# A change to a kernel

A Trainium2 kernel in Tile. Each change is traced through the code before it is run; then its result is given, and at the end why.

## The reference

~~~python
import numpy as np
import jax
import jax.numpy as jnp
def _softmax(x, axis=-1):
    return jax.nn.softmax(x, axis=axis)
def _gelu(x):
    return jax.nn.gelu(x, approximate=True)
def _silu(x):
    return jax.nn.silu(x)
def _sigmoid(x):
    return jax.nn.sigmoid(x)
def _layernorm(x, axis=-1, eps=1e-05):
    m = jnp.mean(x, axis=axis, keepdims=True)
    v = jnp.var(x, axis=axis, keepdims=True)
    return (x - m) / jnp.sqrt(v + eps)
def _scatter_add(tgt, idx, src, axis=0):
    return tgt.at[idx].add(src)
def _segment_sum(src, seg, n):
    return jax.ops.segment_sum(src, seg, n)
kernel_name = 'mk_adaln_ffn_d1_seqx_r2_4aee00'
def setup_inputs(seed: int=0):
    np.random.seed(seed)
    _w = jnp.asarray
    def _rec_inputs():
        import jax
        import jax.numpy as jnp
        _rk = jax.random.key(seed)
        x = -0.000125 + 0.9999 * jax.random.normal(jax.random.fold_in(_rk, 1), (4, 1024, 1024), jnp.float32)
        _lenS = 1024 - jax.random.randint(jax.random.fold_in(_rk, 7), (4,), 0, max(1, 1024 // 4) + 1, jnp.int32)
        _lenS2 = 1024 - jax.random.randint(jax.random.fold_in(_rk, 8), (4,), 0, max(1, 1024 // 4) + 1, jnp.int32)
        fside_BxSxS_0 = -1.52775e-05 + 0.999936 * jax.random.normal(jax.random.fold_in(_rk, 11), (4, 1024, 1024), jnp.float32)
        cond_512 = -5.03954e-05 + 1.00559 * jax.random.normal(jax.random.fold_in(_rk, 12), (4, 256), jnp.float32)
        return (x, fside_BxSxS_0, cond_512)
    x, fside_BxSxS_0, cond_512 = _rec_inputs()
    def _L0_cond_setup():
        import jax, jax.numpy as jnp
        from jax import lax
        import numpy as np
        B, T, C, TD = (8, 1024, 1024, 256)
        def _bi_wkv(r, k, v, w, u, time_emb):
            tf = jax.nn.sigmoid(jnp.sum(time_emb, axis=-1))[:, None, None]
            decay = jnp.exp(-jnp.exp(w.astype(jnp.float32)))[None, :] * (0.5 + 0.5 * tf[:, :, 0])
            kf = k.astype(jnp.float32)
            vf = v.astype(jnp.float32)
            ek = jnp.exp(jnp.minimum(kf, 30.0))
            ekv = ek * vf
            def step(carry, x):
                a, b = carry
                ekv_t, ek_t = x
                a = a * decay + ekv_t
                b = b * decay + ek_t
                return ((a, b), (a, b))
            ekv_t = jnp.swapaxes(ekv, 0, 1)
            ek_t = jnp.swapaxes(ek, 0, 1)
            init = (jnp.zeros_like(decay), jnp.zeros_like(decay))
            _, (nf, df) = lax.scan(step, init, (ekv_t, ek_t))
            _, (nb, db) = lax.scan(step, init, (ekv_t, ek_t), reverse=True)
            nf = jnp.swapaxes(nf, 0, 1)
            df = jnp.swapaxes(df, 0, 1)
            nb = jnp.swapaxes(nb, 0, 1)
            db = jnp.swapaxes(db, 0, 1)
            euk = jnp.exp(jnp.minimum(u.astype(jnp.float32)[None, None, :] + kf, 30.0))
            num = nf + nb - ekv + euk * vf
            den = df + db - ek + euk
            base = jax.nn.sigmoid(r.astype(jnp.float32)) * (num / jnp.maximum(den, 1e-08))
            out = base * (0.8 + 0.2 * tf)
            return out.astype(r.dtype)
        key = jax.random.key(seed)
        ks = jax.random.split(key, 6)
        return {'r': jax.random.normal(ks[0], (B, T, C), dtype=jnp.float32), 'k': jax.random.normal(ks[1], (B, T, C), dtype=jnp.float32), 'v': jax.random.normal(ks[2], (B, T, C), dtype=jnp.float32), 'w': jax.random.normal(ks[3], (C,), dtype=jnp.float32), 'u': jax.random.normal(ks[4], (C,), dtype=jnp.float32), 'time_emb': jax.random.normal(ks[5], (B, TD), dtype=jnp.float32)}
    _L0_cond_all = _L0_cond_setup()
    _L0_cond_in = {k: v for k, v in _L0_cond_all.items() if k in ('w', 'u')}
    del _L0_cond_all
    def _L0_ffn_setup():
        import jax, jax.numpy as jnp
        import numpy as np
        B, L, D = (4, 2048, 1024)
        DF = 4 * D
        CAPACITY_RATIO = 0.5
        key = jax.random.key(seed)
        ks = jax.random.split(key, 4)
        s = 0.02
        return {'x': jax.random.normal(ks[0], (B, L, D), dtype=jnp.float32), 'w_r': jax.random.normal(ks[1], (D,), dtype=jnp.float32) * s, 'b_r': jnp.zeros((), dtype=jnp.float32), 'w1': jax.random.normal(ks[2], (D, DF), dtype=jnp.float32) * s, 'b1': jnp.zeros((DF,), dtype=jnp.float32), 'w2': jax.random.normal(ks[3], (DF, D), dtype=jnp.float32) * s, 'b2': jnp.zeros((D,), dtype=jnp.float32)}
    _L0_ffn_all = _L0_ffn_setup()
    _L0_ffn_in = {k: v for k, v in _L0_ffn_all.items() if k in ('w_r', 'b_r', 'w1', 'b1', 'w2', 'b2')}
    del _L0_ffn_all
    return {'x': x, 'fside_BxSxS_0': fside_BxSxS_0, 'cond_512': cond_512, 'L0_cond_w': _L0_cond_in['w'], 'L0_cond_u': _L0_cond_in['u'], 'L0_ffn_w_r': _L0_ffn_in['w_r'], 'L0_ffn_b_r': _L0_ffn_in['b_r'], 'L0_ffn_w1': _L0_ffn_in['w1'], 'L0_ffn_b1': _L0_ffn_in['b1'], 'L0_ffn_w2': _L0_ffn_in['w2'], 'L0_ffn_b2': _L0_ffn_in['b2']}
def reference(x, fside_BxSxS_0, cond_512, L0_cond_w, L0_cond_u, L0_ffn_w_r, L0_ffn_b_r, L0_ffn_w1, L0_ffn_b1, L0_ffn_w2, L0_ffn_b2):
    import jax
    import jax.numpy as jnp
    def _L0_cond_ref(r, k, v, w, u, time_emb):
        import jax, jax.numpy as jnp
        from jax import lax
        import numpy as np
        B, T, C, TD = (8, 1024, 1024, 256)
        def _bi_wkv(r, k, v, w, u, time_emb):
            tf = jax.nn.sigmoid(jnp.sum(time_emb, axis=-1))[:, None, None]
            decay = jnp.exp(-jnp.exp(w.astype(jnp.float32)))[None, :] * (0.5 + 0.5 * tf[:, :, 0])
            kf = k.astype(jnp.float32)
            vf = v.astype(jnp.float32)
            ek = jnp.exp(jnp.minimum(kf, 30.0))
            ekv = ek * vf
            def step(carry, x):
                a, b = carry
                ekv_t, ek_t = x
                a = a * decay + ekv_t
                b = b * decay + ek_t
                return ((a, b), (a, b))
            ekv_t = jnp.swapaxes(ekv, 0, 1)
            ek_t = jnp.swapaxes(ek, 0, 1)
            init = (jnp.zeros_like(decay), jnp.zeros_like(decay))
            _, (nf, df) = lax.scan(step, init, (ekv_t, ek_t))
            _, (nb, db) = lax.scan(step, init, (ekv_t, ek_t), reverse=True)
            nf = jnp.swapaxes(nf, 0, 1)
            df = jnp.swapaxes(df, 0, 1)
            nb = jnp.swapaxes(nb, 0, 1)
            db = jnp.swapaxes(db, 0, 1)
            euk = jnp.exp(jnp.minimum(u.astype(jnp.float32)[None, None, :] + kf, 30.0))
            num = nf + nb - ekv + euk * vf
            den = df + db - ek + euk
            base = jax.nn.sigmoid(r.astype(jnp.float32)) * (num / jnp.maximum(den, 1e-08))
            out = base * (0.8 + 0.2 * tf)
            return out.astype(r.dtype)
        return _bi_wkv(r, k, v, w, u, time_emb)
    def _L0_ffn_ref(x, w_r, b_r, w1, b1, w2, b2):
        import jax, jax.numpy as jnp
        import numpy as np
        B, L, D = (4, 2048, 1024)
        DF = 4 * D
        CAPACITY_RATIO = 0.5
        b, l, d = x.shape
        k = int(l * CAPACITY_RATIO)
        scores = jnp.einsum('bld,d->bl', x, w_r) + b_r
        _, idx = jax.lax.top_k(scores, k)
        x_sel = jnp.take_along_axis(x, idx[:, :, None], axis=1)
        h = jax.nn.gelu(jnp.einsum('bkd,df->bkf', x_sel, w1) + b1)
        out_sel = jnp.einsum('bkf,fd->bkd', h, w2) + b2
        batch_ix = jnp.arange(b)[:, None]
        out = jnp.zeros_like(x).at[batch_ix, idx].set(out_sel)
        return out
    x = x + _L0_ffn_ref(_L0_cond_ref(x, fside_BxSxS_0, fside_BxSxS_0, L0_cond_w, L0_cond_u, cond_512), L0_ffn_w_r, L0_ffn_b_r, L0_ffn_w1, L0_ffn_b1, L0_ffn_w2, L0_ffn_b2)
    return x
_drawn_inputs = setup_inputs
def setup_inputs(seed=0):
    import zlib
    import numpy as np
    out = dict(_drawn_inputs(seed))
    spreads = {'L0_ffn_b1': (0.0, 0.1), 'L0_ffn_b2': (0.0, 0.1)}
    factors = {}
    for name, (base, spread) in spreads.items():
        noise = np.random.default_rng([zlib.crc32(name.encode()), seed]).standard_normal(out[name].shape)
        drawn = base * np.exp(spread * noise) if base else spread * noise
        out[name] = jnp.asarray(drawn.astype(out[name].dtype))
    for name, factor in factors.items():
        out[name] = (out[name] * factor).astype(out[name].dtype)
    return out
~~~

## The kernel

This version passes the check below. Parts that the changes do not touch are left out, as marked.

~~~python
from contextlib import ExitStack
from itertools import chain
import numpy as np
import concourse.bass as bass
import concourse.tile as tile
from concourse import bass_isa, mybir
from concourse.masks import make_identity
from concourse._compat import with_exitstack
F32 = mybir.dt.float32
F16 = mybir.dt.float16
BF16 = mybir.dt.bfloat16
I32 = mybir.dt.int32
AF = mybir.ActivationFunctionType
ALU = mybir.AluOpType
AX = mybir.AxisListType
PSUM = bass.MemoryType.PSUM
DRAM = bass.MemoryType.DRAM
B, T, C, F, TD = 4, 1024, 1024, 4096, 256
K = T // 2
P = 128
NT = T // P
NC = C // P
NF = F // P
NS = K // P
G = 2
FG = NF // G
FAST, FAST1 = 2, 3
SEVEN = (1, 2, 6, 7, 5, 4, 3)
NP = FG // 2
E30 = float(np.exp(np.float32(30.0)))
@with_exitstack
def adaln_ffn(ctx, tc, x, f, cond, cw, cu, w_r, b_r, w1, b1, w2, b2, out):
    nc = tc.nc
    V, A, PE, PL, SP = nc.vector, nc.scalar, nc.tensor, nc.gpsimd, nc.sync
    const = ctx.enter_context(tc.tile_pool(name="const", bufs=1))
    sm = ctx.enter_context(tc.tile_pool(name="sm", bufs=2))
    dram = ctx.enter_context(tc.tile_pool(name="dram", bufs=1, space=DRAM))
    wpool = ctx.enter_context(tc.tile_pool(name="wpool", bufs=4))
    early = ExitStack()
    rawp = early.enter_context(tc.tile_pool(name="rawp", bufs=3, side="right"))
    first = ExitStack()
    pp1 = first.enter_context(tc.tile_pool(name="pp1", bufs=1))
    pp2 = first.enter_context(tc.tile_pool(name="pp2", bufs=2))
    pq = first.enter_context(tc.tile_pool(name="pq", bufs=1, space=PSUM))
    x_rows = x.rearrange("b t c -> (b t) c")
    out_rows = out.rearrange("b t c -> (b t) c")
    yscr = [dram.tile([T, C], F32, name=f"yscr{b}") for b in range(B)]
    w1s = [dram.tile([P, 4096], F16, name=f"w1s{i}") for i in range(16)]
    w2s = [dram.tile([P, 4096], F16, name=f"w2s{i}") for i in range(16)]
    w1t = [dram.tile([P, 4096], F16, name=f"w1t{i}") for i in range(16)]
    w2t = [dram.tile([P, 4096], F16, name=f"w2t{i}") for i in range(16)]
    ident = const.tile([P, P], F32, name="ident")
    make_identity(nc, ident)
    ones = const.tile([P, P], F32, name="ones")
    PL.memset(ones, 1.0)
    iota = const.tile([P, K], F16, name="iota")
    PL.iota(iota, pattern=[[1, K]], base=0, channel_multiplier=0, allow_small_or_imprecise_dtypes=True)
    tok = const.tile([P, NT], F16, name="tok")
    PL.iota(tok, pattern=[[P, NT]], base=0, channel_multiplier=1, allow_small_or_imprecise_dtypes=True)
    after = const.tile([P, T], mybir.dt.int8, name="after")
# ... lines 61 to 64 left out
    behind = const.tile([P, NT], F32, name="behind")
    PL.iota(behind, pattern=[[-P, NT]], base=T - 1, channel_multiplier=-1, allow_small_or_imprecise_dtypes=True)
    one = const.tile([P, 1], F16, name="one")
    PL.memset(one, 1.0)
    ngd = const.tile([P, 2], F32, name="ngd")
    PL.memset(ngd[:, 0:1], -1e-8)
    PL.memset(ngd[:, 1:2], 1e-8)
    junk_a = const.tile([P, T], BF16, name="junk_a")
    junk_v = const.tile([P, K], BF16, name="junk_v")
    cols = const.tile([P, NF + 2 * NC], F32, name="cols")
# ... lines 75 to 77 left out
    small = pp1.tile([NF + 2 * NC, P], F32, name="small")
    cnd = pp1.tile([P, B * TD // P], F32, name="cnd")
    own = const.tile([P, B], F32, name="own")
    wr_b = const.tile([P, C], F32, name="wr_b")
    b2_b = const.tile([P, C], F32, name="b2_b")
    br_b = const.tile([P, 1], F32, name="br_b")
    def small_inputs():
        A.dma_start(out=small[0:NF, :], in_=b1.rearrange("(a p) -> a p", p=P))
        A.dma_start(out=small[NF : NF + NC, :], in_=cw.rearrange("(a p) -> a p", p=P))
        A.dma_start(out=small[NF + NC : NF + 2 * NC, :], in_=cu.rearrange("(a p) -> a p", p=P))
        A.dma_start(out=cnd, in_=cond.rearrange("b (q t) -> (b q) t", t=B * TD // P))
        PL.affine_select(own, ones[:, 0:B], pattern=[[-P // B, B]], compare_op=ALU.is_ge, fill=0.0, base=0, channel_multiplier=1)
        PL.affine_select(own, own, pattern=[[P // B, B]], compare_op=ALU.is_gt, fill=0.0, base=P // B, channel_multiplier=-1)
    def wide_inputs():
        SP.dma_start(out=wr_b, in_=w_r.rearrange("(o c) -> o c", o=1).to_broadcast([P, C]))
        SP.dma_start(out=br_b, in_=b_r.rearrange("(o c) -> o c", o=1).to_broadcast([P, 1]))
    def step(gen):
        return next(gen, "end") if gen is not None else "end"
    def pow2_scale(dst, src, name, room=0):
        t = sm.tile([P, 1], I32, name=f"pw_t{name}", tag="pw_t")
        e = sm.tile([P, 2], I32, name=f"pw_e{name}", tag="pw_e")
        V.tensor_scalar(t, src.bitcast(I32), 23, None, ALU.logical_shift_right)
        V.tensor_scalar(t, t, 1, None, ALU.add)
        V.tensor_scalar(t, t, 1, None, ALU.logical_shift_right)
        V.tensor_scalar(e[:, 0:1], t, -1, 205 - room, ALU.mult, ALU.add)
        V.tensor_scalar(e[:, 1:2], t, 49 + room, None, ALU.add)
        V.tensor_scalar(dst.bitcast(I32), e, 23, None, ALU.logical_shift_left)
    def sum_all(dst, src):
        r = sm.tile([P, 1], F32, name="sa_r")
        V.tensor_reduce(r, src, AX.X, ALU.add)
        ps = pm.tile([P, 1], F32, name="sa_ps", tag="pm")
        PE.matmul(ps, ones, r, start=True, stop=True)
        V.tensor_copy(dst, ps)
    dec = const.tile([P, B, NC], F32, name="dec")
    gain = const.tile([P, B, NC], F32, name="gain")
    start = const.tile([P, B, NC], F32, name="start")
    ngc = const.tile([P, B], F32, name="ngc")
    b1n = const.tile([P, 1], F32, name="b1n")
    sums = []
    def first_sums():
        r = sm.tile([P, 2], F32, name="sa_r2", bufs=1)
        for i, (_, src) in enumerate(sums):
            V.tensor_reduce(r[:, i : i + 1], src, AX.X, ALU.add)
        yield
        ps = pq.tile([P, 2], F32, name="sa_ps2", tag="kps0")
        PE.matmul(ps, ones, r, start=True, stop=True)
        for i, (dst, _) in enumerate(sums):
            V.tensor_copy(dst, ps[:, i : i + 1])
    def decays():
        psm = pq.tile([P, NF + 2 * NC], F32, name="psm", tag="num")
        PE.transpose(psm, small, ident[0 : NF + 2 * NC, 0 : NF + 2 * NC])
        V.tensor_copy(cols, psm)
        part = const.tile([P, 1], F32, name="part")
        V.tensor_reduce(part, cnd, AX.X, ALU.add)
        V.tensor_scalar(own, own, part, None, ALU.mult)
        dw = const.tile([P, NC], F32, name="dw")
# ... lines 134 to 136 left out
        csum = pq.tile([P, B], F32, name="csum", tag="den", bufs=2)
        PE.matmul(csum, ones, own, start=True, stop=True)
        tf = const.tile([P, B], F32, name="tf")
        A.activation(tf, csum, AF.Tanh, scale=0.5)
        dsc = const.tile([P, B], F32, name="dsc")
        V.tensor_scalar(dsc, tf, 0.25, 0.75, ALU.mult, ALU.add)
        for b in range(B):
            V.tensor_scalar(dec[:, b, :], dw, dsc[:, b : b + 1], None, ALU.mult)
            if b == 0:
                yield
        V.tensor_scalar(tf, tf, 0.5, 0.5, ALU.mult, ALU.add)
        V.tensor_scalar(ngc, tf, -0.1, -0.4, ALU.mult, ALU.add)
        b1s = sm.tile([P, 1], F32, name="b1s", bufs=1)
        A.activation(junk_a[:, 0:NF], b1c, AF.Square, accum_out=b1s)
        yield
        sums.append((b1n, b1s))
    def gains():
        d, c = dec.rearrange("p b n -> p (b n)"), gain.rearrange("p b n -> p (b n)")
        dn = sm.tile([P, B * NC], F32, name="dn", bufs=1)
        V.tensor_scalar(dn, d, 1.0, -1.0, ALU.subtract, ALU.mult)
        V.scalar_tensor_tensor(c, d, 1.0, dn, ALU.add, ALU.mult)
        V.tensor_scalar(c, c, 2.0**-40, None, ALU.max)
        V.reciprocal(dn, c)
        V.tensor_tensor(start.rearrange("p b n -> p (b n)"), d, dn, ALU.mult)
    w1r = w1.rearrange("(kc p) (i c) -> i p kc c", p=P, c=2 * P)
    w2r = w2.rearrange("(i a p) (h c) -> h i p a c", p=P, a=4, h=2)
    frob = [[const.tile([P, 1], F32, name=f"frob{k}{g}") for g in range(G)] for k in range(2)]
    wsc = [[const.tile([P, 2], F32, name=f"wsc{k}{g}") for g in range(G)] for k in range(2)]
    NCH = 16 // G
    def wload(k, i, name, q=SP, pool=None):
        raw = (pool or rawp).tile([P, 2048], F32, name=f"{name}{k}_{i}", tag="big" if pool else "raw")
        if k == 0:
            q.dma_start(out=raw.rearrange("p (a c) -> p a c", a=8), in_=w1r[i])
        else:
            q.dma_start(out=raw.rearrange("p (a c) -> p a c", a=4), in_=w2r[i % 2, i // 2])
        return raw
    def weight_stats(k, g):
        st = const.tile([P, NCH], F32, name=f"st{k}{g}")
# ... lines 175 to 186 left out
        pow2_scale(wsc[k][g], frob[k][g], f"w{k}{g}", room=1)
    def pin(ins):
        tc.keep_in_program_order(ins)
    state = [dict() for _ in range(B)]
    def cond_tile(b, ct):
        st = state[b]
        if ct == 0:
            st["scp"] = sm.tile([P, NT, NC], F32, name="scp")
            st["sqp"] = sm.tile([P, NC], F32, name="sqp")
# ... lines 196 to 199 left out
        def load():
            v["fk"] = cp2.tile([P, NT, P], F32, name="fk", tag="fk")
            SP.dma_start(out=v["fk"], in_=f[b].rearrange("(n p) c -> p n c", p=P)[:, :, cs])
            v["xs"] = cp2.tile([P, NT, P], F32, name="xs", bufs=3)
            SP.dma_start(out=v["xs"], in_=x[b].rearrange("(n p) c -> p n c", p=P)[:, :, cs])
        def s0():
            v["kps"] = kps = pc.tile([P, T], F32, name="kps", tag="pc")
            for n in range(NT):
                PE.transpose(kps[:, n * P : (n + 1) * P], v["fk"][:, n, :], ident)
        def exps():
            v["ek"] = cp1.tile([P, T], F32, name="ek")
            v["eu"] = cp1.tile([P, T], F32, name="eu")
            pin(A.activation(v["ek"], v["kps"], AF.Exp))
            pin(A.activation(v["eu"], v["kps"], AF.Exp, bias=uc[:, ct : ct + 1]))
        def s1():
            V.tensor_scalar(v["ek"], v["ek"], E30, gain[:, b, ct : ct + 1], ALU.min, ALU.mult)
            v["ekv"] = cp1.tile([P, T], F32, name="ekv")
            V.tensor_tensor(v["ekv"], v["ek"], v["kps"], ALU.mult)
            v["euv"] = cp1.tile([P, T], F32, name="euv")
            V.scalar_tensor_tensor(v["euv"], v["eu"], E30, v["kps"], ALU.min, ALU.mult)
            SP.dma_start(out=out[b].rearrange("(n p) c -> p n c", p=P)[:, :, cs], in_=v["xs"])
        def fore(to, src):
            v[to] = z = cp1.tile([P, T], F32, name=to)
            V.tensor_tensor_scan(z, db_, v[src], 0.0, ALU.mult, ALU.add)
            v["z" + to] = z0 = sm.tile([P, 1], F32, name="z0", bufs=4)
            V.tensor_scalar(z0, z[:, T - 1 : T], start[:, b, ct : ct + 1], None, ALU.mult)
        def back(to):
            z = v[to]
            V.tensor_tensor_scan(z[:, ::-1], db_, z[:, ::-1], v["z" + to], ALU.mult, ALU.add)
        def s2():
            fore("df", "ek")
            fore("nf", "ekv")
        def s3():
            back("nf")
        def s4():
            back("df")
            df = v["df"]
            V.scalar_tensor_tensor(df, v["eu"], E30, df, ALU.min, ALU.add)
        def relu():
            v["r0"] = r0 = cp1.tile([P, T], F32, name="r0")
            pin(A.activation(r0, v["df"], AF.Relu, bias=ngd[:, 0:1]))
        def ln():
            pin(A.activation(v["r0"], v["r0"], AF.Ln, bias=ngd[:, 1:2]))
        def recip():
            r0 = v["r0"]
            pin(A.activation(r0, r0, AF.Exp, scale=-1.0))
        def s4b():
            V.tensor_tensor(v["nf"], v["nf"], v["euv"], ALU.add)
        def s5():
            df, nf, r0 = v["df"], v["nf"], v["r0"]
            V.scalar_tensor_tensor(df, df, 1e-8, r0, ALU.max, ALU.mult)
            V.scalar_tensor_tensor(nf, nf, ngc[:, b : b + 1], r0, ALU.mult, ALU.mult)
            V.scalar_tensor_tensor(nf, df, 2.0, nf, ALU.subtract, ALU.mult)
        def s6():
            v["qps"] = qps = pc.tile([P, NT, P], F32, name="qps", tag="pc")
            for n in range(NT):
                PE.transpose(qps[:, n, :], v["nf"][:, n * P : (n + 1) * P], ident)
            v["y"] = cp1.tile([P, NT, P], F32, name="y")
            A.activation(v["y"], v["xs"], AF.Tanh, scale=0.5)
        def s7():
            y = v["y"]
            V.scalar_tensor_tensor(y, y, 1.0, v["qps"], ALU.add, ALU.mult)
            for n in range(NT):
                V.scalar_tensor_tensor(
                    junk_v[:, n % 4 * P : n % 4 * P + P], y[:, n, :], 1.0, wr_b[:, cs], ALU.mult, ALU.mult,
                    accum_out=st["scp"][:, n, ct : ct + 1],
                )
            A.activation(junk_a[:, 0:T], y.rearrange("p n c -> p (n c)"), AF.Square, accum_out=st["sqp"][:, ct : ct + 1])
        def s8():
            SP.dma_start(out=yscr[b].rearrange("(n p) c -> p n c", p=P)[:, :, cs], in_=v["y"])
        v.update(load=load, s0=s0, exps=exps, s1=s1, s2=s2, s3=s3, s4=s4, relu=relu, ln=ln, recip=recip, s4b=s4b, s5=s5, s6=s6, s7=s7, s8=s8)
        return v
    def cond_steps(b):
        tiles = [cond_tile(b, ct) for ct in range(NC)]
        def exps(t, nxt_):
            if nxt_:
                nxt_["s0"]()
            if t:
                t["relu"]()
            with tc.high_priority():
                pin(A.preload_act_table_set("natural_log_exp_and_others"))
                if t:
                    t["ln"]()
                if t:
                    t["recip"]()
                if nxt_:
                    nxt_["exps"]()
                pin(A.preload_act_table_set("gelu_apprx_tanh_and_others"))
        tiles[0]["load"]()
        exps(None, tiles[0])
# ... lines 290 to 317 left out
    def first_tile(ct):
# ... lines 319 to 324 left out
        def load():
            v["fk"] = pp2.tile([P, NT, P], F32, name="fk0")
            (A if ct == 1 else SP).dma_start(out=v["fk"], in_=f[b].rearrange("(n p) c -> p n c", p=P)[:, :, cs])
        def loadx():
            v["xs"] = pp2.tile([P, NT, P], F32, name="xs0", bufs=3)
            (A if ct < 2 else SP).dma_start(out=v["xs"], in_=x[b].rearrange("(n p) c -> p n c", p=P)[:, :, cs])
        def s0():
            v["kps"] = kps = pq.tile([P, T], F32, name="kps0")
            for n in range(NT):
                PE.transpose(kps[:, n * P : (n + 1) * P], v["fk"][:, n, :], ident)
            v["ek"] = pp2.tile([P, T], F32, name="ek0")
            A.activation(v["ek"], kps, AF.Exp)
            if ct == 0:
                V.tensor_scalar(v["ek"], v["ek"], E30, None, ALU.min)
        def s0b():
            v["eu"] = pp2.tile([P, T], F32, name="eu0")
            A.activation(v["eu"], v["kps"], AF.Exp, bias=uc[:, ct : ct + 1])
            v["y"] = pp2.tile([P, NT, P], F32, name="y0", bufs=4)
            A.activation(v["y"], v["xs"], AF.Tanh, scale=0.5)
            if ct > 1:
                PL.tensor_scalar(v["ek"], v["ek"], E30, None, ALU.min)
                PL.tensor_scalar(v["eu"], v["eu"], E30, None, ALU.min)
        def scan2(fw, bw, src):
            v[fw] = pp2.tile([P, T], F32, name=fw + "0")
            V.tensor_tensor_scan(v[fw], db_, v[src], 0.0, ALU.mult, ALU.add)
            v[bw] = pp2.tile([P, T + 1], F32, name=bw + "0")
            V.memset(v[bw][:, T : T + 1], 0.0)
            V.tensor_tensor_scan(v[bw][:, 0:T][:, ::-1], db_, v[src][:, ::-1], 0.0, ALU.mult, ALU.add)
        def sums(name, fw, bw, last):
            v[name] = ps = pq.tile([P, NT, P], F32, name=name, bufs=2 if name == "den" else 1)
            for n in range(NT):
                sl = slice(n * P, (n + 1) * P)
                PE.matmul(ps[:, n, :], v[fw][:, sl], ident, start=True, stop=False)
                PE.matmul(ps[:, n, :], v[bw][:, n * P + 1 : (n + 1) * P + 1], v["dg"], start=False, stop=False)
                PE.matmul(ps[:, n, :], v[last][:, sl], ident, start=False, stop=True)
        def s1():
            v["ekv"] = pp1.tile([P, T], F32, name="ekv0")
            if ct == 1:
                V.tensor_scalar(v["ek"], v["ek"], E30, None, ALU.min)
            V.tensor_tensor(v["ekv"], v["ek"], v["kps"], ALU.mult)
            if ct < 2:
                V.tensor_scalar(v["eu"], v["eu"], E30, None, ALU.min)
            v["euv"] = pp2.tile([P, T], F32, name="euv0")
            V.tensor_tensor(v["euv"], v["eu"], v["kps"], ALU.mult)
            SP.dma_start(out=out[b].rearrange("(n p) c -> p n c", p=P)[:, :, cs], in_=v["xs"])
        def s2():
            v["dg"] = dg = pp2.tile([P, P], F32, name="dg0")
            V.tensor_scalar(dg, ident, d, None, ALU.mult)
            scan2("df", "bb", "ek")
            scan2("nf", "nb", "ekv")
            sums("den", "df", "bb", "eu")
        def s2b():
            sums("num", "nf", "nb", "euv")
        def s3():
            v["r0"] = r0 = pp1.tile([P, NT, P], F32, name="r00")
            A.preload_act_table_set("natural_log_exp_and_others")
            A.activation(r0, v["den"], AF.Relu, bias=ngd[:, 0:1])
            A.activation(r0, r0, AF.Ln, bias=ngd[:, 1:2])
            A.activation(r0, r0, AF.Exp, scale=-1.0)
        def s4():
            r0 = v["r0"]
            v["e"] = e = pp1.tile([P, NT, P], F32, name="e0")
            V.scalar_tensor_tensor(e, v["den"], 1e-8, r0, ALU.max, ALU.mult)
        def s4b():
            r0, y, e = v["r0"], v["y"], v["e"]
            V.scalar_tensor_tensor(r0, v["num"], ngc[:, b : b + 1], r0, ALU.mult, ALU.mult)
            V.scalar_tensor_tensor(e, e, 2.0, r0, ALU.subtract, ALU.mult)
            V.scalar_tensor_tensor(y, y, 1.0, e, ALU.add, ALU.mult)
            SP.dma_start(out=yscr[b].rearrange("(n p) c -> p n c", p=P)[:, :, cs], in_=y)
        def s5():
            y = v["y"]
            for n in range(NT):
                V.scalar_tensor_tensor(
                    junk_v[:, n % 4 * P : n % 4 * P + P], y[:, n, :], 1.0, wr_b[:, cs], ALU.mult, ALU.mult,
                    accum_out=st["scp"][:, n, ct : ct + 1],
                )
            A.activation(junk_a[:, 0:T], y.rearrange("p n c -> p (n c)"), AF.Square, accum_out=st["sqp"][:, ct : ct + 1])
        v.update(load=load, loadx=loadx, s0=s0, s0b=s0b, s1=s1, s2=s2, s2b=s2b, s3=s3, s4=s4, s4b=s4b, s5=s5)
        return v
    def first_cond(extra, later):
        st = state[0]
        st["scp"] = sm.tile([P, NT, NC], F32, name="scp")
        st["sqp"] = sm.tile([P, NC], F32, name="sqp")
# ... lines 408 to 413 left out
        tiles[1]["loadx"]()
        step(later)
        tiles[0]["s0"]()
        step(later)
        tiles[0]["s0b"]()
        wide_inputs()
        for i in range(NC):
# ... lines 421 to 426 left out
            else:
                step(extra)
            if i + 1 < NC:
                tiles[i + 1]["s0"]()
                tiles[i + 1]["s0b"]()
            if i:
                tiles[i - 1]["s2b"]()
            if i < NC - 1:
                step(extra)
            tiles[i]["s2"]()
            if i == 0:
                step(later)
            if i:
                tiles[i - 1]["s4"]()
            if i > 1:
                tiles[i - 2]["s5"]()
            if i:
                tiles[i - 1]["s4b"]()
        step(extra)
        tiles[-1]["s3"]()
        tiles[-1]["s2b"]()
        tiles[-2]["s5"]()
        step(extra)
        step(later)
        both = first_sums()
        step(both)
        tiles[-1]["s4"]()
        step(both)
        tiles[-1]["s4b"]()
        tiles[-1]["s5"]()
        SP.dma_start(out=b2_b, in_=b2.rearrange("(o c) -> o c", o=1).to_broadcast([P, C]))
    def topk_steps(b):
        st = state[b]
        sc = sm.tile([P, NT], F32, name="sc")
        V.tensor_reduce(sc, st["scp"], AX.X, ALU.add)
        V.tensor_scalar(sc, sc, br_b, None, ALU.add)
        m = sm.tile([P, 1], F32, name="m")
        V.tensor_reduce(m, st["sqp"], AX.X, ALU.add)
        st["ma"] = ma = sm.tile([P, 1], F32, name="ma")
        PL.partition_all_reduce(ma, m, P, bass_isa.ReduceOp.max)
        sps = pc.tile([P, T], F32, name="sps", tag="pc")
        for n in range(NT):
            PE.transpose(sps[:, n * P : (n + 1) * P], sc[:, n : n + 1].to_broadcast([P, P]), ident)
        st["ysc"] = ysc = sm.tile([P, 2], F32, name="ysc")
        pow2_scale(ysc, ma, f"y{b}", room=2 if b >= FAST1 else 0)
        if b >= FAST1:
            bts = xp.tile([P, 4, T], F16, name="bts", tag="big")
            ysels = xp.tile([P, 2, C], F32, name="ysels", tag="big")
        yield
        rk = pm.tile([P, NT], F32, name="rk", tag="pm")
        won = sm.tile([P, NT], F32, name="won")
        for n in range(NT):
            lo = n * P
            bt = cp2.tile([P, T], F16, name="bt", bufs=3) if b < FAST1 else bts[:, n % 4, :]
# ... lines 481 to 492 left out
        rank = sm.tile([P, NT], F32, name="rank")
        V.tensor_tensor(rank, rk, won, ALU.add)
        ips = pm.tile([P, NS], F32, name="ips", tag="pm")
        for n in range(NT):
            if n % 2 == 0:
                hots = cp2.tile([P, T], F16, name="hots", tag="bt", bufs=3) if b < FAST1 else bts[:, n // 2, :]
            hot = hots[:, n % 2 * K : n % 2 * K + K]
            V.tensor_scalar(hot, iota, rank[:, n : n + 1], None, ALU.is_equal)
            for s in range(NS):
                PE.matmul(
                    ips[:, s : s + 1], hot[:, s * P : (s + 1) * P], tok[:, n : n + 1],
                    start=(n == 0 and s == 0), stop=(n == NT - 1 and s == NS - 1),
                )
        st["idx"] = idx = sm.tile([P, NS], I32, name="idx")
        V.tensor_copy(idx, ips)
        st["idg"] = idg = sm.tile([P, NS], I32, name="idg", bufs=3)
        V.tensor_scalar(idg, ips, float(b * T), None, ALU.add)
        ysel = [None] * NS
        def gather(s):
            if b == 0:
                ysel[s] = ffn.tile([P, C], F32, name=f"ysel{s}", tag=f"xb{s}")
            else:
                ysel[s] = cp2.tile([P, C], F32, name=f"ysel{s}", tag="fk") if b < FAST1 else ysels[:, s % 2, :]
            PL.indirect_dma_start(
                out=ysel[s], out_offset=None, in_=yscr[b],
                in_offset=bass.IndirectOffsetOnAxis(ap=idx[:, s : s + 1], axis=0),
                bounds_check=T - 1, oob_is_err=False,
            )
        ahead = NS if b == 0 else 2
        for s in range(ahead):
            gather(s)
        yield
        yield
        st["xT"] = xT = ffn.tile([P, NC, 2, K], F16, name="xT")
        if b >= FAST1:
            x32 = [xp.tile([P, 4, K], F32, name=f"x32{h}", tag="big") for h in range(2)]
            st["xS"] = xS = xp.tile([P, NC, 2, K], F16, name="xS", bufs=1)
        for s in range(NS):
            for h in range(2):
                ps = pm.tile([P, 4, P], F32, name="xps", tag="pm")
                for k in range(4):
                    kc = h * 4 + k
                    PE.transpose(ps[:, k, :], ysel[s][:, kc * P : (kc + 1) * P], ident)
                hi = xT[:, h * 4 : h * 4 + 4, 0, s * P : (s + 1) * P]
                lo = xT[:, h * 4 : h * 4 + 4, 1, s * P : (s + 1) * P]
                A.activation(hi, ps, AF.Copy, scale=st["ysc"][:, 0:1])
                V.scalar_tensor_tensor(lo, ps, st["ysc"][:, 0:1], hi, ALU.mult, ALU.subtract)
                if b >= FAST1:
                    A.activation(x32[h][:, :, s * P : (s + 1) * P], ps, AF.Copy)
            if s + ahead < NS:
                gather(s + ahead)
            yield
        if b >= FAST1:
            for h in range(2):
                a11, a21, a12, a22 = x32[h].rearrange("p (m a) (t c) -> a t p m c", a=2, t=2).rearrange("a t p m c -> (a t) p m c")
                left_sums(a22, a11, a21, a12, a11, a12, a21, a22)
                for q in range(2):
                    src = x32[h][:, 2 * q : 2 * q + 2, :]
                    hi, lo = [xS[:, 4 * h + 2 * q : 4 * h + 2 * q + 2, i, :] for i in range(2)]
                    A.activation(hi, src, AF.Copy, scale=st["ysc"][:, 0:1])
                    V.scalar_tensor_tensor(lo, src, st["ysc"][:, 0:1], hi, ALU.mult, ALU.subtract)
                    yield
    def base_load(b):
        st = state[b]
        st["xb"] = []
        for s in range(NS):
            t = ffn.tile([P, C], F32, name=f"xb{s}")
            PL.indirect_dma_start(
                out=t, out_offset=None, in_=x_rows,
                in_offset=bass.IndirectOffsetOnAxis(ap=st["idg"][:, s : s + 1], axis=0),
                bounds_check=B * T - 1, oob_is_err=False,
            )
            st["xb"].append(t)
    def base_bias(b, s):
        t = state[b]["xb"][s]
        V.tensor_tensor(t, t, b2_b, ALU.add)
    def h_scale(b, g):
        st = state[b]
        hb = sm.tile([P, 1], F32, name="hb")
        V.tensor_scalar(hb, st["ma"], frob[0][g], b1n, ALU.mult, ALU.add)
        V.tensor_scalar(hb, hb, 2.0, None, ALU.mult)
        hsc = sm.tile([P, 2], F32, name="hsc", bufs=3)
        pow2_scale(hsc, hb, f"h{b}{g}", room=2 if b >= FAST else 0)
        iv1 = sm.tile([P, 1], F32, name="iv1", bufs=3)
        V.tensor_tensor(iv1, st["ysc"][:, 1:2], wsc[0][g][:, 1:2], ALU.mult)
        st["hsc"], st["iv1"] = hsc, iv1
    order = []
    for b in range(B):
        for g in range(G):
            if b < FAST1:
                order += [(0, g * NCH + i) for i in range(NCH)]
            else:
                order += [(3, (g * NCH + i, t)) for i in range(0, NCH, 2) for t in range(4)]
            if b < FAST:
                order += [(1, (g * NCH // 2 + i) * 2 + h) for h in range(2) for i in range(NCH // 2)]
            else:
                order += [(2, (g, p, q)) for p in SEVEN for q in range(2)]
    NO = 2 * 16
    wt_of = {}
    def fetch(n, q=SP):
        if n >= len(order) or n in wt_of:
            return
        k, i = order[n]
        if n < NO:
            wt_of[n] = [wload(k, i, "raw", q), None]
            return
        wt = wpool.tile([P, 2, 2048], F16, name=f"w{n}", tag="w")
        if k < 2:
            SP.dma_start(out=wt.rearrange("p a c -> p (a c)"), in_=(w1s, w2s)[k][i])
        elif k == 3:
            i, t = i
            src, q = ((w1s, (0, 2)), (w1t, (1, 3)), (w1t, (0, 2)), (w1s, (3,)))[t]
            for x in range(2):
                part = src[i + x].rearrange("p (q r) -> p q r", q=4)[:, q[0] : q[-1] + 1 : 2]
                dst = wt.rearrange("p a (x r) -> p a x r", x=2)[:, 0 : len(q), x]
                SP.dma_start(out=dst, in_=part)
        else:
            g, p, q = i
            src, h, a = {1: (w2s, 0, 0), 2: (w2s, 0, 1), 3: (w2s, 1, 1), 4: (w2t, 0, 1), 5: (w2t, 0, 0), 6: (w2t, 1, 1), 7: (w2t, 1, 0)}[p]
            dst = wt.rearrange("p i (r c) -> i p r c", c=512)
            for j in range(2):
                part = src[(g * NCH // 2 + q * 2 + j) * 2 + h].rearrange("p (r a c) -> a p r c", a=2, c=512)
                SP.dma_start(out=dst[j], in_=part[a])
        wt_of[n] = [None, wt]
    converted = set()
    def split(k, wt, raw, scale, part):
        if k == 0:
            qs = slice(2 * part, 2 * part + 2)
            src = raw.rearrange("p (m q c) -> p q m c", m=4, q=4)[:, qs]
            dst = wt.rearrange("p x (y c) -> p (x y) c", c=P).rearrange("p (q l m) c -> l p q m c", q=4, l=2)
            hi, lo = dst[0][:, qs], dst[1][:, qs]
            A.activation(hi, src, AF.Copy, scale=scale)
            for q in range(2):
                V.scalar_tensor_tensor(lo[:, q], src[:, q], scale, hi[:, q], ALU.mult, ALU.subtract)
        else:
            sl = slice(part * 1024, part * 1024 + 1024)
            A.activation(wt[:, 0, sl], raw[:, sl], AF.Copy, scale=scale)
            V.scalar_tensor_tensor(wt[:, 1, sl], raw[:, sl], scale, wt[:, 0, sl], ALU.mult, ALU.subtract)
    def convert(n, part):
        if n >= NO or (n, part) in converted:
            return
        converted.add((n, part))
        k, i = order[n]
        if part == 0:
            wt_of[n][1] = wpool.tile([P, 2, 2048], F16, name=f"w{k}_{i}", tag="w")
        raw, wt = wt_of[n]
        split(k, wt, raw, wsc[k][i // NCH][:, 0:1], part)
    def right_sums(b11, b12, b21, b22):
        for out, x, y in ((b11, b12, b11), (b12, b22, b12), (b22, b22, b11), (b21, b21, b22)):
            V.tensor_tensor(out, x, y, ALU.subtract)
            yield
    def left_sums(s1, s2, s3, s4, a11, a12, a21, a22):
        for out, x, y, op in (
            (s1, a21, a22, ALU.add), (s3, a11, a21, ALU.subtract), (s2, s1, a11, ALU.subtract), (s4, a12, s2, ALU.subtract),
        ):
            V.tensor_tensor(out, x, y, op)
    def combine1_steps(tiles, stage=None):
        for i in tiles:
            raw = wload(0, i, "rawt", pool=stage)
            yield
            q = raw.rearrange("p (m q c) -> q p m c", m=4, q=4)
            yield from right_sums(*q)
            wt = stage.tile([P, 2, 2048], F16, name=f"vt{i}", tag="big") if stage else wpool.tile([P, 2, 2048], F16, name=f"vt{i}", tag="w")
            for part in range(2):
                split(0, wt, raw, wsc[0][i // NCH][:, 0:1], part)
                yield
            SP.dma_start(out=w1t[i], in_=wt.rearrange("p a c -> p (a c)"))
    def combine_steps():
        for i in range(NCH):
            raws = [wload(1, 2 * i + h, "rawt") for h in range(2)]
            yield
            (b11, b21), (b12, b22) = [r.rearrange("p (m a c) -> a p m c", m=2, a=2) for r in raws]
            yield from right_sums(b11, b12, b21, b22)
            for h in range(2):
                wt = wpool.tile([P, 2, 2048], F16, name=f"wt{i}{h}", tag="w")
                for part in range(2):
                    split(1, wt, raws[h], wsc[1][2 * i // NCH][:, 0:1], part)
                    yield
                SP.dma_start(out=w2t[2 * i + h], in_=wt.rearrange("p a c -> p (a c)"))
    def store(n):
        if 0 <= n < NO:
            k, i = order[n]
            SP.dma_start(out=(w1s, w2s)[k][i], in_=wt_of[n][1].rearrange("p a c -> p (a c)"))
    def l1_slot(b, g, n, j, fl):
# ... lines 677 to 680 left out
        ps = pm.tile([P, K], F32, name="l1", tag="pm")
# ... lines 682 to 690 left out
        if b < FAST:
            ht = ffn.tile([P, 2, K], F16, name=f"h{fl}")
            st["hs"].append(ht)
            h32 = h32p.tile([P, K], F32, name="h32")
        else:
            if not odd:
                st["h2"] = h32p.tile([P, 2, K], F32, name="h2", tag="h32")
            h2 = st["h2"]
            h32 = h2[:, odd, :]
        def act():
            A.activation(h32, ps, AF.Gelu_apprx_tanh, bias=b1c[:, fc : fc + 1], scale=iv1)
            if b < FAST:
                A.activation(ht[:, 0, :], h32, AF.Copy, scale=hsc[:, 0:1])
        def dve():
            V.scalar_tensor_tensor(ht[:, 1, :], h32, hsc[:, 0:1], ht[:, 0, :], ALU.mult, ALU.subtract)
        if b < FAST:
            return [("a", act), ("v", dve)]
        return [("a", act)] + ([("v", lambda: left_operands(b, k, h2, hsc))] if odd else [])
    def left_operands(b, k, h2, hsc):
        a11, a12, a21, a22 = h2[:, 0, 0:256], h2[:, 1, 0:256], h2[:, 0, 256:512], h2[:, 1, 256:512]
        sums = h32p.tile([P, 4, 256], F32, name="hsum", bufs=1)
        t0 = ffn.tile([P, 2, 2, 256], F16, name="t0", tag=f"h{k}")
        t1 = ffn.tile([P, 2, 2, 256], F16, name="t1", tag=f"h{NP + k}")
        t2 = hx.tile([P, 2, 2, 256], F16, name=f"t2{k}")
        t3 = hx.tile([P, 2, 1, 256], F16, name=f"t3{k}")
# ... lines 716 to 721 left out
    def couple_steps(b, g, i, n):
        st = state[b]
        xT, xS, hsc, iv1 = st["xT"], st["xS"], st["hsc"], st["iv1"]
        h2 = xp.tile([P, 2, 2, K], F32, name="h2c", tag="big")
# ... lines 726 to 729 left out
        def gelu(x, e, cs, src=None):
            fc = 2 * (i + x) + e
            dst = h2[:, x, e, cs]
            A.activation(dst, dst if src is None else src, AF.Gelu_apprx_tanh, bias=b1c[:, fc : fc + 1], scale=iv1)
        def after(p, x, acc):
# ... lines 735 to 737 left out
            elif p in (2, 5, 4):
                dst = h[:, int(p == 5), lo if p == 2 else hi]
                V.tensor_tensor(dst, acc, dst, ALU.add)
                if p == 5:
                    gelu(x, 1, hi)
# ... lines 743 to 747 left out
        for p in SEVEN:
# ... lines 749 to 753 left out
            for x in range(2):
                if not again:
                    banks[bank, x] = pm.tile([P, 512], F32, name=f"l1_{bank}", tag="pm")
# ... lines 757 to 764 left out
    def seven_steps(b, n):
# ... lines 766 to 770 left out
        def mm(p, q, tb, pairs):
            wt = wt_of[n[p, q]][1].rearrange("p i (l m c) -> p l i m c", l=2, m=2)
            chain_ = {1: 0, 6: 0, 5: 0, 3: 0, 2: 1, 7: 2, 4: 2}[p]
            if p in (1, 2, 7) and (chain_, tb) not in banks:
                banks[chain_, tb] = pm.tile([P, 512], F32, name=f"acc{chain_}", tag="pm")
# ... lines 776 to 787 left out
        def read(acc, dsts):
            def go():
                for s, cs in dsts:
                    V.scalar_tensor_tensor(xb[s][:, cs], acc, iv2, xb[s][:, cs], ALU.mult, ALU.add)
            return go
        to = {1: (0, lo), 2: (0, lo), 6: (2, lo), 7: (2, hi), 5: (2, hi), 4: (2, lo), 3: (0, hi)}
# ... lines 794 to 799 left out
    def l2_slot(b, g, n, i, half, j):
# ... lines 801 to 804 left out
        for s in (2 * j, 2 * j + 1):
            if i == 0:
                st["acc"][s] = pm.tile([P, 512], F32, name="acc", tag="pm")
# ... lines 808 to 811 left out
                PE.matmul(acc, ht[:, 0, ss], wt[:, 0, a, :], start=(i == 0 and a == 0), stop=False)
                PE.matmul(acc, ht[:, 0, ss], wt[:, 1, a, :], start=False, stop=False)
                PE.matmul(acc, ht[:, 1, ss], wt[:, 0, a, :], start=False, stop=(last_i and a == 3))
        if not last_i:
            return None
        iv2, hsl = st["iv2"], slice(half * 512, (half + 1) * 512)
        pairs = [(st["xb"][s], st["acc"][s]) for s in (2 * j, 2 * j + 1)]
        def fin():
            for xb, acc in pairs:
                V.scalar_tensor_tensor(xb[:, hsl], acc, iv2, xb[:, hsl], ALU.mult, ALU.add)
        return fin
    def scatter(b, s):
        st = state[b]
        ins = PL.indirect_dma_start(
            out=out_rows, out_offset=bass.IndirectOffsetOnAxis(ap=st["idg"][:, s : s + 1], axis=0),
            in_=st["xb"][s], in_offset=None, bounds_check=B * T - 1, oob_is_err=False,
        )
        for other in st["scat"]:
            tc.declare_no_dep(ins.ins, other.ins, reason="the ranks are a permutation: no two slots hold the same token")
        st["scat"].append(ins)
    stats = weight_stats(0, 0)
    with tc.manual_schedule():
        later = decays()
        first_cond(stats, later)
        first.close()
        pc = ctx.enter_context(tc.tile_pool(name="pc", bufs=1, space=PSUM))
        pm = ctx.enter_context(tc.tile_pool(name="pm", bufs=6, space=PSUM))
        ffn = ctx.enter_context(tc.tile_pool(name="ffn", bufs=1))
        h32p = ctx.enter_context(tc.tile_pool(name="h32p", bufs=2))
        conds = ExitStack()
        cp1 = conds.enter_context(tc.tile_pool(name="cp1", bufs=1))
        cp2 = conds.enter_context(tc.tile_pool(name="cp2", bufs=2))
        stats2 = weight_stats(1, 0)
        step(stats2)
        fetch(0)
        fetch(1)
        for n, _ in enumerate(topk_steps(0)):
            if n == 0:
                step(stats)
            if n == 3:
                h_scale(0, 0)
                for p in range(3):
                    convert(p // 2, p % 2)
                fetch(2, PL)
        stats = stats2
    tc.no_sync_barrier()
    gains()
    later = []
    n = -1
    prep = None
    xp = None
    def last_cond_done():
        nonlocal xp, prep
        conds.close()
        xp = ctx.enter_context(tc.tile_pool(name="xp", bufs=5, reuse_waits="tile"))
        return
        yield
    for b in range(B):
        st = state[b]
        st["acc"] = [None] * NS
        st["scat"] = []
        if b == FAST:
            early.close()
            hx = ctx.enter_context(tc.tile_pool(name="hx", bufs=1, side="right", reuse_waits="tile"))
        base_load(b)
        nxt = None
        if b + 1 < B:
            nxt = chain(cond_steps(b + 1), last_cond_done() if b + 2 == B else (), topk_steps(b + 1))
        if b == FAST - 1:
            prep = chain(combine_steps(), combine1_steps(range(NCH)))
        s = 0
        s0 = 20 if b >= FAST1 else 4
        pace = {"l1": (6, 8, 5, 99)[b], "l2": 99, "l7": 3, "lc": 99}
        for g in range(G):
            st["hs"], st["ops"] = [], []
            seven = None
            if b < FAST1:
                work = [("l1", i, j, 0) for i in range(NCH) for j in range(2)]
            else:
                work = [("lc", i, j, 0) for i in range(0, NCH, 2) for j in range(14)]
            first2 = len(work)
            if b < FAST:
                work += [("l2", i, j, h) for h in range(2) for i in range(NCH // 2) for j in range(2)]
            else:
                work += [("l7", p, q, tb) for p in range(7) for q in range(2) for tb in range(2)]
            for w, (kind, i, j, half) in enumerate(work):
                head = {"l1": j == 0, "l2": j == 0, "l7": half == 0, "lc": j % 4 == 0}[kind]
                n += head
                if head:
                    fetch(n + 2)
                    if n + 3 >= NO and prep is None:
                        fetch(n + 3)
                if w == first2:
                    st["iv2"] = sm.tile([P, 1], F32, name="iv2")
                    V.tensor_tensor(st["iv2"], st["hsc"][:, 1:2], wsc[1][g][:, 1:2], ALU.mult)
                acts, dves = [q for q in later if q[0] == "a"], [q for q in later if q[0] == "v"]
                fins = [q for q in later if q[0] == "f"]
                later = []
                for q in acts + fins:
                    q[1]()
                if kind in ("l7", "lc"):
                    for q in dves:
                        q[1]()
                    dves = []
                if kind == "l1":
                    later += l1_slot(b, g, n, j, 2 * i + j)
                elif kind == "lc":
                    if j == 0:
                        couple = couple_steps(b, g, g * NCH + i, n)
                    later += next(couple)
                elif kind == "l2":
                    fin = l2_slot(b, g, n, i, half, j)
                    if fin:
                        later.append(("f", fin))
                else:
                    if w == first2:
                        seven = seven_steps(b, {(p, q): n + 2 * k + q for k, p in enumerate(SEVEN) for q in range(2)})
                    later += next(seven)
                if b == 0:
                    convert(n + 1, j)
                    if j == 1:
                        store(n)
                    if s in (15, 31):
                        stats = weight_stats(*((0, 1) if s == 15 else (1, 1)))
                        step(stats)
                    elif s % 3 != 2 or s in (29, 44):
                        step(stats)
                if nxt is not None and w % pace[kind] != 2:
                    step(nxt)
                for q in dves:
                    q[1]()
                for _ in range(2 if b == FAST - 1 else s % 2):
                    step(prep)
                if s0 <= s < s0 + NS:
                    base_bias(b, s - s0)
                if g == 0 and w == len(work) - 2:
                    h_scale(b, 1)
                if g == 1 and w == len(work) - 1 and b + 1 < B:
                    while step(nxt) != "end":
                        pass
                    while step(prep) != "end":
                        pass
                    if b + 2 == B:
                        prep = combine1_steps(range(NCH, 2 * NCH), xp)
                    h_scale(b + 1, 0)
                s += 1
        for q in later:
            q[1]()
        later = []
        for q in range(NS):
            scatter(b, (q + 2) % NS if b >= FAST else q)
_INS = [
    'x', 'fside_BxSxS_0', 'cond_512', 'L0_cond_w', 'L0_cond_u', 'L0_ffn_w_r', 'L0_ffn_b_r',
    'L0_ffn_w1', 'L0_ffn_b1', 'L0_ffn_w2', 'L0_ffn_b2',
]
_OUTS = [((4, 1024, 1024), 'float32')]
def kernel(**inputs):
    import numpy as _np
    import concourse.bacc as _bacc
    import concourse.tile as _tile
    from concourse import mybir as _mybir
    from concourse.bass_utils import run_bass_kernel_spmd as _run
    nc = _bacc.Bacc("TRN2", target_bir_lowering=False, num_devices=1)
    arrays, args = {}, []
    for name in _INS:
        a = _np.ascontiguousarray(inputs[name])
        if a.ndim == 0:
            a = a.reshape(1)
        arrays[f"in_{name}_dram"] = a
        args.append(nc.dram_tensor(f"in_{name}_dram", a.shape, _mybir.dt.from_np(a.dtype), kind="ExternalInput").ap())
    for i, (shape, dtype) in enumerate(_OUTS):
        dt = _mybir.dt.from_np(_np.dtype(dtype))
        args.append(nc.dram_tensor(f"out_{i}_dram", shape, dt, kind="ExternalOutput").ap())
    with _tile.TileContext(nc) as tc:
        adaln_ffn(tc, *args)
    r = _run(nc, [arrays], core_ids=[0])
    got = tuple(r.results[0][f"out_{i}_dram"] for i in range(len(_OUTS)))
    return got[0]
~~~

## The check

Each version is built for the chip and then run in the instruction-level simulator with its race detector on. The run must end, and the outputs must be finite and agree with the reference within bounds. A version can fail by a data race, a semaphore race, a deadlock, NaN or inf, wrong values, a read of memory that it has not written, or a refusal by the build. The simulator fills memory that was never written with NaN and refuses most reads of bytes that still belong to an earlier tile. Tile gives a tile its slot at its first write; tiles of one tag take their slots in the order in which the code first writes them, while other ready work may be reordered; a deadlock over slots is found when the kernel is built.

## Change 1, to the kernel above

~~~diff
--- before.py
+++ after.py
@@ -565,7 +565,7 @@
             st["xb"].append(t)
     def base_bias(b, s):
         t = state[b]["xb"][s]
-        V.tensor_tensor(t, t, b2_b, ALU.add)
+        pin(V.tensor_tensor(t, t, b2_b, ALU.add))
     def h_scale(b, g):
         st = state[b]
         hb = sm.tile([P, 1], F32, name="hb")
@@ -880,8 +880,8 @@
         if b == FAST - 1:
             prep = chain(combine_steps(), combine1_steps(range(NCH)))
         s = 0
-        s0 = 20 if b >= FAST1 else 4
-        pace = {"l1": (6, 8, 5, 99)[b], "l2": 99, "l7": 3, "lc": 99}
+        s0 = 20 if b >= FAST1 else 3
+        pace = {"l1": (8, 8, 5, 99)[b], "l2": 99, "l7": 3, "lc": 99}
         for g in range(G):
             st["hs"], st["ops"] = [], []
             seven = None
@@ -940,12 +940,15 @@
                     step(nxt)
                 for q in dves:
                     q[1]()
-                for _ in range(2 if b == FAST - 1 else s % 2):
+                for _ in range(2 if b < FAST1 or kind == "l7" else 0):
                     step(prep)
                 if s0 <= s < s0 + NS:
                     base_bias(b, s - s0)
                 if g == 0 and w == len(work) - 2:
                     h_scale(b, 1)
+                    if b >= FAST1:
+                        while step(prep) != "end":
+                            pass
                 if g == 1 and w == len(work) - 1 and b + 1 < B:
                     while step(nxt) != "end":
                         pass
~~~

### Trace

1. The hunks, in order.
- Hunk 1: the `V.tensor_tensor(t, t, b2_b, ALU.add)` of `base_bias` is wrapped in `pin`; it touches `xb[s]` and `b2_b`.
- Hunk 2: `s0` goes from 4 to 3 for b < 3; `pace["l1"]` for b=0 goes from 6 to 8.
- Hunk 3: `step(prep)` runs twice per item when b < 3 or `kind == "l7"`, otherwise never; it touches `rawp`, `wpool` tag "w", `xp` tag "big", `w1t`, `w2t`.
- Hunk 4: for b=3, `prep` is drained at g=0, w = len(work)-2.

2. Constants: NF=32, FG=16, NCH=8, NS=4, FAST=2, FAST1=3. Items per group: b=0,1 have 16+16; b=2 has 16+28; b=3 has 56+28=84.

3. Does `base_bias` at s=3..6 read unwritten data? `base_load(b)` writes all four `xb` before the g loop, and `b2_b` is loaded in `first_cond`. The first accumulate into `xb` comes in l2 or l7, at w ≥ 16, so the bias add still precedes it.

4. Does `pin` close a cycle? Other pins sit on ScalarE activations of `cond_steps(b+1)`, traced in the same loop. Any order the pin keeps is the traced order, and every data edge also runs forward in the trace. For b=0 the `xb{s}` slots are shared with `ysel`, whose readers are traced earlier in `topk_steps(0)`. For b>0 they wait on `scatter(b-1)`, also earlier. No backward edge is formed.

5. Pace for b=0: `w % 6 == 2` skipped w=2, 8, 14; `w % 8 == 2` skips 2, 10. `nxt` gains one step per group. `topk_steps(1)` allocates `xT` with one slot, read by l1 of b=0 up to s=47. Steps taken by s=47: 14+15+14=43, against 13+15+13=41 before (l2 skips w%99==2, which never occurs at w ≥ 16, so the true counts are 44 and 42). b=1 already runs with these 44 steps over the same `cond_steps`, followed by the yield-free `last_cond_done`. The yields of `cond_steps` are left out, but the generator is the same for both batches, so `xT` is allocated no earlier relative to l1 than in that case. ScalarE interleaving with `weight_stats` is not printed.

6. Hunk 3 by batch. b=0: `prep` is None, `step` returns "end". b=1: two steps before and after. b=2: `prep = combine1_steps(range(NCH, 2 * NCH), xp)` is set at the end of b=1 (`b + 2 == B` holds at b=2, not b=1, so this is corrected: it is set at the last item of b=2). During b=2 `prep` is the exhausted chain, and extra steps do nothing.

7. b=3: `prep` makes `w1t[8..15]`, with 1+4+2=7 yields per tile, 56 in all, and a 57th step issues the store of `w1t[15]`. Old schedule: one step per odd s, i=8 finished near s=15, with `xp` tiles interleaved in the couples. New schedule: none in w=0..55, then two per item from w=56. After w=82 there are 27×2=54 steps, and the drain finishes the rest.

8. When are these read? `order` for b=3, g=0 has 16 entries of kind 3 and then 14 of kind 2. Let N be the first index. lc heads fall at j=0, 4, 8, 12, four per couple, 16 in total. l7 heads fall at even w from 56 to 82, with n = N+16+(w-56)/2. `prep` is not None, so only `fetch(n + 2)` runs. The g=1 entries start at N+30 = (8, t=0), which reads `w1s`. It is fetched at n=N+28, w=80. N+31 = (8, t=1) reads `w1t[8]` and `w1t[9]`, fetched at w=82. The store of the k-th tile is traced at step 7k+1: step 8 for tile 8 and step 15 for tile 9, near w=63. Both precede the fetch. `w1t[10..15]` are fetched in g=1, after the drain at w=82. Every read follows its write in the trace.

9. Slots of tag "big", bufs=5. From `topk_steps(3)`: `bts`, `ysels` and two `x32`, all with readers traced before b=3. `h2c` belongs to the couples; its last deferred `left_operands` runs from `later` at w=56, before that item's `step(prep)`. Each tile i then holds `raw` and `vt`, 8 KiB each per partition, released by `split` and the store. Two tiles are live per i, below five. The first g=1 `h2c` waits only on earlier readers. `fetch` on SP needs "w" slots that l7 matmuls free, and those do not depend on `prep`. `couple_steps` and `seven_steps` are partly left out.

10. Scale: `split` uses `wsc[0][1]`, written during b=0. No new PSUM use, shape or pool size appears, so values and space are unchanged.

11. Weighing: no printed line yields a fault. The riskiest new access is the fetch of `w1t[8]` and `w1t[9]` at w=82, closed by `SP.dma_start(out=w1t[i], ...)` traced near w=63 on tracked DRAM tiles; the drain covers the later tiles. A slot deadlock through `pin` stays a small possibility. The version is expected to pass.

Verdict before the run: it passes the check (chance of passing: 85 in 100).

### Result

The version passed the check.

## Why change 1 passed

A near version produced NaN or inf:

~~~text
NonfiniteError: w1t15_129 has 262144 nan elements, 100%
~~~

From that version to this one:

~~~diff
--- before.py
+++ after.py
@@ -566,5 +566,5 @@
     def base_bias(b, s):
         t = state[b]["xb"][s]
-        V.tensor_tensor(t, t, b2_b, ALU.add)
+        pin(V.tensor_tensor(t, t, b2_b, ALU.add))
     def h_scale(b, g):
         st = state[b]
@@ -881,6 +881,6 @@
             prep = chain(combine_steps(), combine1_steps(range(NCH)))
         s = 0
-        s0 = 20 if b >= FAST1 else 4
-        pace = {"l1": (6, 8, 5, 99)[b], "l2": 99, "l7": 3, "lc": 99}
+        s0 = 20 if b >= FAST1 else 3
+        pace = {"l1": (8, 8, 5, 99)[b], "l2": 99, "l7": 3, "lc": 99}
         for g in range(G):
             st["hs"], st["ops"] = [], []
@@ -941,5 +941,5 @@
                 for q in dves:
                     q[1]()
-                for _ in range(2 if b == FAST - 1 else s % 2 if s > 14 else 0):
+                for _ in range(2 if b < FAST1 or kind == "l7" else 0):
                     step(prep)
                 if s0 <= s < s0 + NS:
@@ -947,4 +947,7 @@
                 if g == 0 and w == len(work) - 2:
                     h_scale(b, 1)
+                    if b >= FAST1:
+                        while step(prep) != "end":
+                            pass
                 if g == 1 and w == len(work) - 1 and b + 1 < B:
                     while step(nxt) != "end":
~~~

The riskiest place is the last batch, where `prep = combine1_steps(range(NCH, 2 * NCH), xp)` must store `w1t[8..15]` before `fetch(n + 2)` reads them. Each tile takes 7 yields, and the store of tile 15 is traced at step 57.

The near version stepped with `s % 2 if s > 14 else 0`. The last couple of g=1 reads `w1t[14]` and `w1t[15]`; its t=1 entry is fetched at g=1, w=40, s=124. Odd s from 15 to 123 give 55 steps: enough for `w1t[14]` (step 50), short of 57. The fetch read a DRAM tile with no earlier writer, which the simulator fills with NaN, hence "w1t15_129 has 262144 nan elements, 100%"; 262144 is 128×2×1024, one `part`. The kernel above escaped with plain `s % 2`: 62 steps by s=123.

This version takes two steps per l7 item, storing `w1t[8]` at w=59 and `w1t[9]` at w=63, ahead of their first fetch at w=82. Those steps alone reach 56 by w=83 and stop in the lc items, so `while step(prep) != "end"` under `if b >= FAST1` is what stores `w1t[15]`. The rule comes from the code: a scratch tile's store must be traced before its fetch, since dependencies follow trace order.

On a chip. No chip run of this version is shown, and a pass in the simulator leaves that open.

The trace in hindsight. Step 8 decided it: the `w1t` stores precede their fetches, and the drain covers the rest. Step 5 corrected its first counts of 43 and 41: by s=47 they are 14+16+14=44 and 13+16+13=42. It is false at "followed by the yield-free `last_cond_done`": `b + 2 == B` chains that generator at b=2 only, not at b=1. Its "b=1 already runs with these 44 steps" holds, but it closed the `xT` question by inference over left-out lines of `cond_steps`. Step 6 corrected its own slip. Steps 4 and 9 rested on unprinted builder behaviour and left-out lines of `couple_steps`; the pass settles the `pin` deadlock and the "big" slot doubt for this build."}

To carry over. When the pacing of a generator that fills DRAM scratch changes, count its steps up to each prefetch and confirm that every store, the last one after the final yield included, is traced before its first fetch.
